# A change to a kernel

A Trainium2 kernel in raw Bass. Each change is traced through the code before it is run; then its result is given, and at the end why.

## The inputs

From the reference program:

~~~python
kernel_name = 'mk_macaron_d1_jaxref_r8_2928b3'
~~~

The reference program's inputs, by name, type and shape:

~~~text
L0_attn_hidden_states: float32 [8, 256, 128]
L0_attn_Wq: float32 [128, 128]
L0_attn_Wk: float32 [128, 128]
L0_attn_Wv: float32 [128, 128]
L0_attn_conv_q: float32 [128, 4]
L0_attn_conv_k: float32 [128, 4]
L0_attn_conv_v: float32 [128, 4]
L0_attn_Wb: float32 [128, 4]
L0_attn_fir_s: float32 [128, 3]
L0_attn_fir_m: float32 [128, 15]
L0_attn_fir_l: float32 [128, 64]
L0_attn_gW1: float32 [2688, 256]
L0_attn_gb1: float32 [256]
L0_attn_gW2: float32 [256, 20]
L0_attn_gb2: float32 [20]
L0_attn_log_tau: float32 [4]
L0_attn_eps_logit: float32 [4, 5]
L0_attn_norm_w: float32 [32]
L0_attn_Wo: float32 [128, 128]
L0_ffn_w1_w: float32 [512, 128]
L0_ffn_w1_s: float32 [512]
L0_ffn_w2_w: float32 [512, 128]
L0_ffn_w2_s: float32 [512]
L0_ffn_h1_w: float32 [512, 512]
L0_ffn_h1_s: float32 [512]
L0_ffn_h2_w: float32 [512, 512]
L0_ffn_h2_s: float32 [512]
L0_ffn_w3_w: float32 [128, 512]
L0_ffn_w3_s: float32 [128]
~~~

## The kernel

This version passes the check below. Parts that the changes do not touch are left out, as marked.

~~~python
from contextlib import ExitStack
import concourse.bass as bass
from concourse import mybir
ALU = mybir.AluOpType
ACT = mybir.ActivationFunctionType
AX_X = mybir.AxisListType.X
F32 = mybir.dt.float32
F32R = mybir.dt.float32r
B, L, D, H, P = 8, 256, 128, 4, 5
DH = D // H
HID = 512
KT = HID // 128
TILE = 512
NT = B * L // TILE
NCH = L // DH
TAPS = 4
PAD = 4
HIST, WIN = 64, 96
# ... lines 19 to 25 stand in the diff
    s += [("mean", f, 0), ("mean", f, 1)]
    s += [("turn", 2, 1)] if last else [("flag", f, 0), ("scan", f, 1)]
    s += [("var", f, 0), ("var", f, 1)]
    for a in range(0, NT, 2):
        b = a + 1
        more = a + 2 < NT
        if more and not last:
            s += [("up", f, a), ("flag", f, 1), ("up", f, b), ("in", f, a + 2), ("in", f, b + 2)]
# ... lines 34 to 52 left out
FIR_ORDER = (0, 1, 4, 5, 8, 9, 12, 13, 10, 11, 14, 15, 2, 3, 6, 7)
def sums(q):
    return [(k, 2, q) for k in ("r1", "r2", "r3")]
def att_steps():
    s = []
    for t in range(2):
        s += [("qkv", 2, t), ("mean", 2, t + 2), ("window", 2, 2 * t), ("window", 2, 2 * t + 1),
              ("var", 2, t + 2), ("sumsq", 2, t)]
# ... lines 61 to 90 stand in the diff
    return RING_A.get(kind, 0), RING_D.get(kind, 0)
def before(kinds, weight=lambda s: 1):
    out, n = {}, 0
    for s in STEPS:
        out[s] = n
# ... lines 96 to 98 left out
ANY = {s[0] for s in STEPS}
A_AT, _ = before(ANY, lambda s: ring_of(s)[0])
D_AT, _ = before(ANY, lambda s: ring_of(s)[1])
LAYERS = ("up", "hid1", "hid2")
SET_AT, _ = before(LAYERS)
USED_AT, _ = before(("hid1", "hid2", "down"))
USERS = [s for s in STEPS if s[0] in ("hid1", "hid2", "down")]
# ... lines 106 to 124 stand in the diff
    with ctx:
        def sb(name, shape, dt=F32, c=ctx):
            return c.enter_context(nc.sbuf_tensor(name, shape, dt))
        def sem(name):
            return ctx.enter_context(nc.semaphore(name))
        ps_a = [ctx.enter_context(nc.psum_tensor(f"ps_a{i}", [128, 512], F32)) for i in range(NRING)]
        ps_d = ctx.enter_context(nc.psum_tensor("ps_d", [128, NRING, 512], F32))
# ... lines 132 to 137 left out
        eye = sb("eye", [128, DH])
# ... lines 139 to 145 left out
        vec = sb("vec", [128, 56])
        ct = ExitStack()
        toep = sb("toep", [128, 2, H, WIN, 8], F32, ct)
        ct.close()
        wst_1 = sb("w_in1", [128, 6144])
# ... lines 151 to 164 left out
        arena = sb("arena", [128, ARENA], F32, c2)
        xnp = sb("xnp", [128, 2, B, PAD + L], F32R, c2)
        c2.close()
        c3 = ExitStack()
        acts.append(sb("acts1", [128, 3, 2, KT, TILE], F32R, c3))
        sb("small1", [128, AO["xt"] - AO["small"]], F32, c3)
        w_f.append(sb("w_f1", [128, 5632], F32R, c3))
        gbuf_1 = sb("gbuf1", [128, 4, TILE], F32, c3)
# ... lines 173 to 179 stand in the diff
        c3.close()
        def at(name, *shape):
            n = 1
            for s in shape:
                n *= s
            v = arena[:, AO[name]:AO[name] + n]
            if len(shape) == 1:
                return v
            names = "abcdef"[:len(shape)]
            return v.rearrange(f"p ({' '.join(names)}) -> p {' '.join(names)}", **dict(zip(names, shape)))
# ... lines 190 to 198 left out
        kq = at("kq", 2, 16, 128)
        kn = at("kn", 16, 128)
        vb = at("vb", 16, 128)
        vpad = at("vpad", B, HIST + L)
        vt = [at(f"vt{g}", 128, 32) for g in range(G)]
        alt = [at("alt", G, H, NCH, 3, DH)[:, 1 - g] for g in range(G)]
        xt = at("xt", G, H, NCH, DH)
# ... lines 206 to 219 stand in the diff
        o_sq = at("osq", DH, DH)
        o_c = at("oc", 2 * TILE)
        sm = at("small", 1536)
        qs = at("qs", 10, TILE)
        sq_p = at("sq", 2, DH, DH)
        lg = [at("lg", 2 * TILE), at("paths", G, P, 2 * TILE)[:, 1, 0]]
# ... lines 226 to 232 stand in the diff
        x_dram = d["x"].rearrange("(a j p) c -> a p j c", j=4, p=128)
        out_dram = out.rearrange("(a j p) c -> a p j c", j=4, p=128)
        tflat = toep[:, :, :, :, :].rearrange("p a h d x -> p (a h d x)")
        taps = tflat[:, 0:1536]
        proj = tflat[:, 1536:2048].rearrange("p (i n) -> p i n", i=4)
# ... lines 238 to 244 left out
        ms, var, rt, t2 = (sm[:, 704 + 32 * k:736 + 32 * k] for k in range(4))
# ... lines 246 to 248 left out
        def vc(name, i=0, n=1):
            return vec[:, V[name] + i:V[name] + i + n]
# ... lines 251 to 259 left out
        def x_ready(e, f, t):
            if f == 0:
                e.wait_ge(S["act_a"], A_AT[("in", 0, t)] + 1)
            elif f == 2:
                e.wait_ge(S["dve_d"], D_AT[("down", 0, t)] + 1)
            else:
                e.wait_ge(S["dve_d"], D_AT[("wo", 2, t)] + 1)
        def part_entry(e, f):
            if f == 2:
                e.wait_ge(S["dve_d"], D_AT[("down", 0, NT - 1)] + 1)
# ... lines 270 to 279 left out
        def load_weights(e, stage, first, second, rest):
            e.dma_start(stage[:, 0:512], d["w1"]).then_inc(first, 16)
            e.dma_start(stage[:, 512:1024], d["w2"]).then_inc(first, 16)
# ... lines 283 to 289 left out
                rows = bass.AP(d["fir"].tensor, d["fir"].offset + (4 * h + grp) * 384 * 8, [[24, WIN], [8, WIN], [1, 8]])
# ... lines 291 to 293 left out
        def _(e):
# ... lines 295 to 300 left out
            e.dma_start(taps, d["taps"].to_broadcast([128, 1536])).then_inc(S["ld_proj"], 16)
# ... lines 302 to 304 left out
            for pair in range(2):
                if pair:
                    e.wait_ge(S["pe_a"], A_AT[("gsum", 0, 0)] + 1)
                for h2 in range(2):
                    r = D + 128 * (2 * pair + h2)
                    src = bass.AP(d["gW1"].tensor, d["gW1"].offset + r * 2 * D,
                                  [[2 * D, 128], [HID * 2 * D, P], [1, 2 * D]])
                    e.dma_start(g_rows[:, h2], src).then_inc(S["ld_gate"], 16)
            e.wait_ge(S["conv_round"], 1)
            e.wait_ge(S["mask_done"], 1)
            load_toep(e, 0)
            load_toep(e, 1)
            e.wait_ge(S["pe_d"], D_AT[("gram", 2, 1)] + H)
            for grp, last_use in ((2, 1), (3, 5), (0, 11), (1, 15)):
                e.wait_ge(S["pe_a"], A_AT[("fir", 2, last_use)] + 1)
                load_toep(e, grp)
            e.wait_ge(S["pe_a"], A_AT[("logit", 2, 1)] + 1)
            load_weights(e, w_in[1], S["ld_w2"], S["ld_h2"], S["ld_h2"])
            for t in range(NT):
                e.wait_ge(S["act_a"], A_AT[("out", 1, t)] + 1)
                e.dma_start(out_dram[t], store[t]).then_inc(S["st_out"], 16)
            e.wait_ge(S["st_out"], 16 * NT)
        @blk.gpsimd
        def _(e):
            step = [0]
            def own(ins):
                step[0] += 1
                ins.then_inc(S["pool_step"], 1)
                e.wait_ge(S["pool_step"], step[0])
            own(e.memset(vc("lneps"), LN_EPS))
            e.memset(vc("rt0"), 0.0).then_inc(S["eps_set"], 1)
# ... lines 336 to 341 left out
            e.tensor_tensor(cent_w[:, :], ident[:, :], mean_w[:, :], ALU.subtract).then_inc(S["consts"], 1)
# ... lines 343 to 347 left out
            for which, op in ((0, ALU.is_gt), (1, ALU.is_ge)):
                own(e.affine_select(out=mtmp[:, which], in_=mtmp[:, which], compare_op=op, fill=0.0,
                                    base=0, pattern=[[1, 128]], channel_multiplier=-1))
            for q in range(4):
# ... lines 352 to 357 stand in the diff
            own(e.memset(xnp[:, 0, :, 0:PAD].bitcast(F32), 0.0))
            e.memset(xnp[:, 1, :, 0:PAD].bitcast(F32), 0.0).then_inc(S["xn_pad"], 1)
            part_entry(e, 2)
            own(e.memset(vpad[:, :, 0:HIST], 0.0))
            e.memset(vec[:, 54:55], 0.0).then_inc(S["pad_zero"], 1)
            e.wait_ge(S["dve_xn"], VAR_AT[("var", 2, NT - 1)] + 1)
            own(e.memset(at("tinv0", DH * DH), 0.0))
            e.memset(at("tinv0", DH * DH)[:, 0:DH * DH:DH + 1], 1.0).then_inc(S["eye_done"], 1)
            e.wait_ge(S["pe_a"], A_AT[("qkv", 2, NT - 1)] + 4)
# ... lines 367 to 385 stand in the diff
            def own(ins):
                step[0] += 1
                ins.then_inc(S["act_step"], 1)
            def settle():
                e.wait_ge(S["act_step"], step[0])
            e.dma_start(vec[:, 0:NVEC], d["vec"]).then_inc(S["ld_vec"], 16)
            e.wait_ge(S["eps_set"], 1)
            own(e.activation(vc("rt0"), vc("lneps"), ACT.Abs_reciprocal_sqrt))
            def numbers():
# ... lines 395 to 398 left out
                own(e.activation(vc("eeps", 0, P), vc("epsl", 0, P), ACT.Exp, scale=-1.0))
                settle()
                e.activation(vc("lntau"), vc("etau"), ACT.Ln, bias=1.0).then_inc(S["vec_act"], 1)
            def squares(q):
                p, g = STATS[q]
                if q >= 2:
                    e.wait_ge(S["dve_stat"], q - 1)
                if p == 4:
# ... lines 407 to 413 stand in the diff
            def late(kind, i):
                if kind == "soft":
                    e.wait_ge(S["dve_sub"], i + 1)
                    e.activation(ex5[:, i], ex5[:, i], ACT.Exp).then_inc(S["act_exp"], 1)
                    preload(ACT.Gelu if i else ACT.Abs_reciprocal_sqrt)
                elif kind == "osq":
                    r = slice(HB * (i % 2), HB * (i % 2) + HB)
                    e.wait_ge(S["summed"], i if i else 1)
                    e.activation(o_sq[:, r], paths[0][:, i // 2, r], ACT.Square).then_inc(S["act_osq"], 1)
                elif kind == "rms":
                    e.wait_ge(S["dve_ms"], i + 1)
                    e.activation(rt, var, ACT.Abs_reciprocal_sqrt).then_inc(S["act_rms"], 1)
                    preload(ACT.Gelu if i else ACT.Sqrt)
            for s in STEPS:
                kind, f, i = s
                a, dd = A_AT[s], D_AT[s]
# ... lines 430 to 433 left out
                if kind == "in":
                    e.wait_ge(S["pe_a"], a + 1)
                    e.activation(tile(x_t, i), bank[:, :], ACT.Copy).then_inc(S["act_a"], 1)
# ... lines 437 to 439 left out
                elif kind == "gsum":
                    r = slice(64 * i, 64 * i + 64)
                    e.wait_ge(S["pe_a"], a + 1)
                    e.activation(gate_s[r, :], bank[r, 0:2 * D], ACT.Copy).then_inc(S["act_a"], 1)
                elif kind == "mean":
# ... lines 445 to 447 left out
                    e.wait_ge(S["pe_d"], dd + 1)
                    e.activation(lnb[f]["sq"][:, i % 2], ps_d[:, dd % NRING], ACT.Square).then_inc(S["act_sq"], 1)
# ... lines 450 to 459 left out
                elif kind == "up":
# ... lines 461 to 464 left out
                    for m in range(KT + 1):
                        if m < KT:
# ... lines 467 to 470 left out
                            e.activation(gbuf[f][:, gi % 4], ps_a[(a + m) % NRING][:, :], ACT.Silu,
                                         scale=vc("s1", m)).then_inc(S["act_a"], 1)
# ... lines 473 to 501 left out
                elif kind == "qkv":
# ... lines 503 to 507 left out
                    for w in range(4):
                        e.wait_ge(S["pe_a"], a + w + 1)
                        src = ps_a[(a + w) % NRING][:, :]
                        if w == 2:
                            e.activation(vpad[:, 2 * i:2 * i + 2, HIST:HIST + L],
                                         src.rearrange("p (b t) -> p b t", b=2), ACT.Silu).then_inc(S["act_a"], 1)
                        elif w == 3:
                            e.activation(qs[:, 4 + k2], src, ACT.Tanh, scale=0.5).then_inc(S["act_a"], 1)
                        else:
                            e.activation(qs[:, 2 * w + k2], src, ACT.Silu).then_inc(S["act_a"], 1)
                    e.wait_ge(S["act_a"], a + 2)
                    for w in range(2):
                        e.activation(qs[:, 6 + 2 * w + k2], qs[:, 2 * w + k2], ACT.Square).then_inc(S["act_ss"], 1)
                elif kind == "sumsq":
                    for w in range(2):
                        y = ny[:, 2 * w + i % 2]
                        e.wait_ge(S["pe_d"], dd + w + 1)
                        own(e.activation(y, ps_d[:, (dd + w) % NRING], ACT.Abs_reciprocal_sqrt, bias=vc("l2eps")))
                        settle()
                        e.activation(qs[:, 6 + 2 * w + i % 2], y, ACT.Square, scale=0.5 ** 0.5).then_inc(S["act_nt"], 1)
                elif kind in ("window", "token"):
                    e.wait_ge(S["pe_a"], a + 1)
                    if kind == "window":
                        e.activation(vt[i // 8][0:WIN, :, 4 * (i % 8):4 * (i % 8) + 4],
                                     bank[0:WIN, :].rearrange("p (w c) -> p c w", w=4), ACT.Copy
                                     ).then_inc(S["act_a"], 1)
                    else:
                        g, n = i % 4 // 2, 4 * (i % 2)
                        dst = (alt[g][:, :, n:n + 4, 2], vk[:, g, :, n:n + 4, 0], vk[:, g, :, n:n + 4, 1])[i // 4]
                        e.activation(dst.rearrange("p h n c -> p n h c"),
                                     bank[:, :].rearrange("p (n h c) -> p n h c", n=4, h=H), ACT.Copy
                                     ).then_inc(S["act_a"], 1)
                elif kind == "fir":
                    e.wait_ge(S["pe_a"], a + 1)
                    c = 8 * (i // 4) + 4 * (i % 2)
# ... lines 543 to 548 stand in the diff
                                 ).then_inc(S["act_a"], 1)
                elif kind == "bo":
                    e.wait_ge(S["pe_a"], a + 1)
                    e.activation(bo[:, i // 4, :, i % 4].rearrange("p n x c -> p n (x c)"),
                                 bank[:, :].rearrange("p (n c) -> p n c", n=NCH), ACT.Copy).then_inc(S["act_a"], 1)
                elif kind == "sq":
                    squares(i)
                    if i == LAST_STAT[0]:
# ... lines 557 to 563 stand in the diff
                    e.wait_ge(S["ld_h2"], 48)
                    e.activation(w_f[1][:, :], w_in[1][:, 0:5632], ACT.Copy).then_inc(S["w2_round"], 1)
                elif kind == "gate":
                    if i >= 2:
                        e.wait_ge(S["pe_a"], A_AT[("logit", 2, i - 2)] + 1)
                    for m in range(2):
                        e.wait_ge(S["pe_a"], a + m + 1)
                        e.activation(hid[i // 2][:, i % 2, m], ps_a[(a + m) % NRING][:, :], ACT.Gelu,
                                     bias=vc("gb1", m)).then_inc(S["act_a"], 1)
                    if i == 3:
                        preload(ACT.Silu)
                elif kind == "logit":
                    if i == 0:
                        e.wait_ge(S["nums"], 1)
                    if i == 2:
                        e.wait_ge(S["o_turned"], 1)
                    e.wait_ge(S["pe_a"], a + 1)
                    e.activation(tile(lg[i // 2], i % 2), bank[:, :], ACT.Identity, bias=vc("gbt"), scale=vc("itau")
                                 ).then_inc(S["act_a"], 1)
                    if i == 1:
                        preload(ACT.Exp)
                elif kind == "addmix":
                    e.wait_ge(S["pe_a"], a + 1)
                    src = bank[:, :].rearrange("p (t c) -> p t c", c=DH)
                    own(e.activation(paths[0][:, i, 0:HB], src, ACT.Copy))
                    e.activation(o_sq[:, 0:HB], src, ACT.Square).then_inc(S["act_a"], 1)
                elif kind in ("soft", "osq", "rms"):
                    late(kind, i)
                elif kind == "out":
                    e.wait_ge(S["pe_a"], a + 1)
                    e.activation(store[i], bank[:, :].rearrange("p (j c) -> p j c", j=4), ACT.Copy
                                 ).then_inc(S["act_a"], 1)
        @blk.tensor
        def _(e):
            def take_a(n):
                if n >= NRING:
                    e.wait_ge(S["act_a"], n - NRING + 1)
                return ps_a[n % NRING]
            def take_d(n):
                if n >= NRING:
                    e.wait_ge(S["dve_d"], n - NRING + 1)
                return ps_d[:, n % NRING]
# ... lines 606 to 620 left out
            def up(s, low):
# ... lines 622 to 627 left out
            def down(s, low):
# ... lines 629 to 652 left out
            def wo(i):
                e.wait_ge(S["o_turned"], i // 2 + 1)
                e.matmul(take_d(D_AT[("wo", 2, i)]), wo_w[:, :], tile(o_c, i % 2), start=True, stop=True).then_inc(S["pe_d"], 1)
            def sumsq(i):
# ... lines 657 to 661 left out
            for s in STEPS:
                kind, f, i = s
                a, dd = A_AT[s], D_AT[s]
# ... lines 665 to 721 left out
                elif kind in ("window", "token"):
# ... lines 723 to 726 left out
                    if kind == "window" and i % 4 == 0:
                        e.wait_ge(S["act_a"], A_AT[("qkv", 2, i // 4)] + 3)
# ... lines 729 to 736 left out
                    last.then_inc(S["pe_a"], 1)
                elif kind == "gram":
                    e.wait_ge(S["dve_nrm"], NT * (i + 1) // 2)
                    for h in range(H):
# ... lines 741 to 748 left out
                        last.then_inc(S["pe_d"], 1)
                elif kind == "fir":
                    grp, half = i // 4, i // 2 % 2
                    if i == FIR_ORDER[8 * half]:
                        e.wait_ge(S["act_a"], A_AT[("window", 2, 8 * half + 7)] + 1)
                    if i % 2 == 0:
                        e.wait_ge(S[f"ld_t{grp % 2}"], 64 * (3 - grp // 2 if half else 1 + grp // 2))
                    bank = take_a(a)
                    for c4 in range(4):
                        dl = 4 * (i % 2) + c4
                        for h in range(H):
                            last = e.matmul(bank[32 * h:32 * h + 32, WIN * c4:WIN * c4 + WIN],
# ... lines 761 to 770 stand in the diff
                            r = slice(32 * b, 32 * b + 32)
                            last = e.matmul(bank[r, 64 * n:64 * n + 64], xt[r, g, h, n],
                                            vk[r, g, h, n].rearrange("p x c -> p (x c)"), start=True, stop=True)
                    last.then_inc(S["pe_a"], 1)
                elif kind in ("aq", "bo"):
                    g, b = i // 4, i % 4
                    e.wait_ge(S["act_a"], A_AT[("yy", 2, 4 * g + 3)] + 1)
# ... lines 778 to 783 left out
                    last.then_inc(S["pe_d" if kind == "aq" else "pe_a"], 1)
                elif kind == "rec":
                    g, n = i // NCH, i % NCH
                    if n == 1:
                        e.wait_ge(S["dve_d"], D_AT[("aq", 2, 4 * g + 3)] + 1)
                    e.wait_ge(S["state"], (NCH - 1) * g + n)
                    bank = take_d(dd)
# ... lines 791 to 798 stand in the diff
                    for m in range(2):
                        c = slice(128 * m, 128 * m + 128)
                        bank = take_a(a + m)[:, :]
                        for n, (hw, hx) in enumerate(((0, 0), (0, 1), (1, 0))):
                            e.matmul(bank.rearrange("p (b t) -> p b t", b=2), gate_x[:, hw, c],
                                     xnp[:, hx, 2 * i:2 * i + 2, PAD:PAD + L], start=n == 0, stop=False)
                        e.matmul(bank, gate_s[:, c], tile(st_t, i), start=False, stop=True).then_inc(S["pe_a"], 1)
                elif kind == "logit":
# ... lines 807 to 809 left out
                    for m in range(2):
                        e.wait_ge(S["act_a"], A_AT[("gate", 2, i)] + m + 1)
                        last = e.matmul(bank, gate_2[:, m, :], hid[i // 2][:, i % 2, m], start=m == 0, stop=m == 1)
                    last.then_inc(S["pe_a"], 1)
                elif kind == "addmix":
# ... lines 815 to 818 left out
                    last.then_inc(S["pe_a"], 1)
                elif kind == "wo" and i < 2:
                    wo(i)
                elif kind == "out":
                    e.wait_ge(S["dve_d"], D_AT[("down", 1, i)] + 1)
# ... lines 824 to 826 left out
                    last.then_inc(S["pe_a"], 1)
        @blk.vector
        def _(e):
            step = [0]
            def own(ins):
                step[0] += 1
                ins.then_inc(S["dve_step"], 1)
            def settle():
                e.wait_ge(S["dve_step"], step[0])
            def numbers():
                e.wait_ge(S["vec_act"], 1)
                own(e.tensor_scalar(vc("mtau"), vc("ltau"), 0.0, 0.5, ALU.max, ALU.add))
                own(e.tensor_scalar(vc("epsd", 0, P), vc("eeps", 0, P), 1.0, 5.0, ALU.add, ALU.mult))
                settle()
                own(e.tensor_tensor(vc("mtau"), vc("mtau"), vc("lntau"), ALU.add))
# ... lines 842 to 872 left out
            def late(kind, i):
                if kind == "wo":
                    dd = D_AT[("wo", 2, i)]
                    e.wait_ge(S["pe_d"], dd + 1)
                    e.tensor_tensor(tile(x_t, i), tile(x_t, i), ps_d[:, dd % NRING], ALU.add).then_inc(S["dve_d"], 1)
# ... lines 878 to 900 left out
                elif kind == "mul":
                    g, r = i // 2, slice(HB * (i % 2), HB * (i % 2) + HB)
                    w = pr5[:, g, r].rearrange("p t c -> p c t").unsqueeze(3).to_broadcast([128, P, HB, DH])
                    if i == 0:
                        e.tensor_tensor(pall[:, :, g, r], pall[:, :, g, r], w, ALU.mult).then_inc(S["mixed"], 1)
                    else:
                        own(e.tensor_tensor(pall[:, :, g, r], pall[:, :, g, r], w, ALU.mult))
                elif kind == "add":
# ... lines 909 to 914 left out
                    e.tensor_tensor(paths[0][:, g, r], paths[0][:, g, r], paths[4][:, g, r], ALU.add
                                    ).then_inc(S["summed"], 1)
                elif kind == "rms":
                    if i == 0:
                        e.wait_ge(S["act_a"], A_AT[("addmix", 2, 0)] + 1)
                    e.wait_ge(S["act_osq"], (1, 3)[i])
                    own(e.tensor_reduce(ms, o_sq, AX_X, ALU.add))
                    settle()
                    e.tensor_scalar(var, ms, 1.0 / DH, RMS_EPS, ALU.mult, ALU.add).then_inc(S["dve_ms"], 1)
                elif kind == "scale":
# ... lines 925 to 930 left out
                    settle()
                    own(e.tensor_tensor(paths[0][:, i], paths[0][:, i], rt.unsqueeze(2).to_broadcast([128, DH, DH]),
                                        ALU.mult))
                    settle()
                    if i:
                        e.wait_ge(S["pe_d"], D_AT[("wo", 2, 1)] + 1)
                    e.transpose(o_c.rearrange("p (x t) -> p t x", t=DH), paths[0][:, i].rearrange("p t c -> p (t c)")
# ... lines 938 to 954 stand in the diff
                if s in ENTRY:
                    part_entry(e, ENTRY[s])
                if kind == "mean":
                    pass
                elif kind == "var":
# ... lines 960 to 966 left out
                    if s == ("var", 2, 0):
                        e.wait_ge(S["pe_a"], A_AT[("up", 0, NT - 1)] + KT)
                        e.wait_ge(S["pe_d"], D_AT[("up", 0, NT - 1)] + KT)
# ... lines 970 to 972 left out
                    else:
                        if i >= 2:
                            e.wait_ge(S["pe_d"], D_AT[("up", f, i - 2)] + KT)
# ... lines 976 to 978 left out
                    e.tensor_tensor(lo, u, hi.bitcast(F32), ALU.subtract).then_inc(S["dve_xn"], 1)
                elif kind == "up":
                    j = SET_AT[s]
                    set_free(e, j)
                    for m in range(KT + 1):
                        if m < KT:
                            e.wait_ge(S["pe_d"], dd + m + 1)
                            e.wait_ge(S["act_a"], a + m + 1)
                            if KT * j + m >= 2:
                                e.wait_ge(S["dve_lo"], KT * j + m - 1)
# ... lines 989 to 1007 left out
                elif kind in ("hid1", "hid2"):
                    j = SET_AT[s]
                    for m in range(KT):
                        e.wait_ge(S["act_a"], a + m + 1)
                        e.tensor_tensor(acts[f][:, j % 3, 1, m], gbuf[f][:, (KT * j + m) % 4],
                                        acts[f][:, j % 3, 0, m].bitcast(F32), ALU.subtract).then_inc(S["dve_lo"], 1)
# ... lines 1014 to 1018 left out
                elif kind == "down":
                    e.wait_ge(S["pe_d"], dd + 1)
                    if f == 1 and i >= 2:
                        e.wait_ge(S["pe_a"], A_AT[("out", 1, i - 2)] + 1)
                    e.scalar_tensor_tensor(out=fin[:, i % 2] if f == 1 else tile(x_t, i), in0=ps_d[:, dd % NRING],
                                           scalar=vc("s3h"), in1=tile(x_t, i), op0=ALU.mult, op1=ALU.add
                                           ).then_inc(S["dve_d"], 1)
                elif kind == "sumsq":
                    k2 = i % 2
                    e.wait_ge(S["act_a"], A_AT[("qkv", 2, i)] + 4)
# ... lines 1029 to 1034 left out
                    for w in range(2):
                        src, t, y = qs[:, 2 * w + k2], qs[:, 6 + 2 * w + k2], ny[:, 2 * w + k2]
                        e.wait_ge(S["act_nt"], 2 * i + w + 1)
                        refine(ps_d[:, (dd + w) % NRING], t, y, src, src, L2_EPS,
                               [chunked(kq[:, 1] if w == 0 else kn, i)[:, b] for b in range(2)],
                               lambda ap: [plain(ap)[:, b] for b in range(2)], 1, dd + w + 1)
                    settle()
                    e.tensor_tensor(chunked(kq[:, 0], i), chunked(kn, i), plain(qs[:, 4 + k2]), ALU.mult
                                    ).then_inc(S["dve_nrm"], 1)
# ... lines 1044 to 1072 stand in the diff
                                vpad[:, 4 * i:4 * i + 4, HIST:HIST + L].rearrange("p b (w t) -> p t b w", t=DH)
# ... lines 1074 to 1090 stand in the diff
                    parts = slice(0, 2 if n < NCH - 1 else 1)
                    e.tensor_tensor(bo[:, g, n, :, parts], bo[:, g, n, :, parts], ps_d[:, dd % NRING, 0:256].rearrange(
# ... lines 1093 to 1099 stand in the diff
                                bo[:, i, :, :, 0].rearrange("p n b t -> p t b n")).then_inc(S["path3"], 1)
                elif kind in ("r1", "r2", "r3"):
                    p, g = STATS[i]
# ... lines 1103 to 1126 stand in the diff
                    late(kind, i)
                elif kind == "wo" and i < 2:
                    late(kind, i)
_OUT = (B * L, D)
def lay_out(x):
# ... lines 1132 to 1135 left out
    fir = np.zeros((D, 128, 3), np.float32)
# ... lines 1137 to 1143 left out
    vec = [cols("L0_ffn_w1_s"), cols("L0_ffn_w2_s"), cols("L0_ffn_h1_s"), cols("L0_ffn_h2_s"), cols("L0_ffn_w3_s"),
# ... lines 1145 to 1166 left out
~~~

## The check

Each version is built for the chip and then run in the instruction-level simulator with its race detector on. The run must end, and the outputs must be finite and agree with the reference within bounds. A version can fail by a data race, a semaphore race, a deadlock, NaN or inf, wrong values, a read of memory that it has not written, or a refusal by the build. The simulator fills memory that was never written with NaN and refuses most reads of bytes that still belong to an earlier tile. The race detector takes semaphore waits and drains, with what follows from them, as order. Queue order serves between TensorE's matmuls and transposes, except in the row-tile case below; on another engine it does not order a compute instruction's write after an earlier compute instruction's read, whatever the distance. It also counts as data races, when nothing orders them, two engines on one PSUM bank and 32-partition quadrant, reads included; two matmuls from different row tiles of one tiling mode into one bank and quadrant; and two Pool instructions in which different Q7 cores both read or both write the same 16 partitions, the cores being counted from each operand's start partition. A wait on an engine's compute instruction covers its earlier compute instructions. Most reads of SBUF or PSUM bytes last written under another tensor's name are refused, padding included.

## Change 1, to the kernel above

~~~diff
--- before.py
+++ after.py
@@ -19,7 +19,7 @@
 LN_EPS, L2_EPS, RMS_EPS = 1e-5, 1e-6, 1e-5
 HB, G = DH // 2, 2
 NRING = 4
-SPLIT = 4
+SOLVED = (4, 6, 9, 12, HB - 1)
 def ffn_steps(f):
     last = f == 1
     s = [] if last else [("in", f, 0), ("in", f, 1), ("scan", f, 0)]
@@ -61,30 +61,31 @@
     s += [("qkv", 2, 2), ("window", 2, 4), ("window", 2, 5), ("sumsq", 2, 2), ("qkv", 2, 3), ("gram", 2, 0), ("lmat", 2, 0),
           ("window", 2, 6), ("window", 2, 7), ("solve", 2, 0), ("sumsq", 2, 3)]
     fir = [("fir", 2, i) for i in FIR_ORDER]
-    s += fir[0:4] + [("gram", 2, 1), ("lmat", 2, 1), ("solve", 2, 2), ("xt", 2, 0)]
-    s += [("token", 2, i) for i in (0, 1, 4, 5, 8, 9, 2, 3, 6, 7, 10, 11)]
-    s += [("window", 2, i) for i in range(8, 16)] + fir[4:12]
-    s += [("yy", 2, k) for k in range(4)] + [("turn4", 2, 0), ("turn4", 2, 1), ("sq", 2, 0), ("sq", 2, 1)] + sums(0)
-    s += [("aq", 2, 0), ("r1", 2, 1), ("aq", 2, 1), ("r2", 2, 1), ("aq", 2, 2), ("r3", 2, 1), ("aq", 2, 3), ("sq", 2, 2),
-          ("bo", 2, 0), ("bo", 2, 1), ("sq", 2, 3), ("bo", 2, 2), ("bo", 2, 3)] + sums(2) + [("r1", 2, 3), ("first", 2, 0)]
-    beside = {1: [fir[12], ("r2", 2, 3)], 2: [fir[13], ("r3", 2, 3), ("sq", 2, 4)], 3: [fir[14], ("r1", 2, 4)],
-              4: [fir[15], ("numbers", 2, 0)], 5: [("r2", 2, 4)], 6: [("r3", 2, 4)], 7: []}
+    s += fir[0:4] + [("solve", 2, 1), ("gram", 2, 1), ("lmat", 2, 1)]
+    s += [("token", 2, i) for i in (0, 1, 4, 5, 8, 9)] + [("zz", 2, k) for k in range(4)]
+    s += [("turn4", 2, 0)] + [("ww", 2, k) for k in range(4)] + [("turn4", 2, 1), ("r1", 2, 0), ("numbers", 2, 0)]
+    s += [("yy", 2, k) for k in range(4)] + [("token", 2, 10), ("token", 2, 11), ("r2", 2, 0)]
+    s += [("aq", 2, k) for k in range(4)] + [("bo", 2, k) for k in range(4)] + [("first", 2, 0)]
+    beside = {1: [("token", 2, 2), ("token", 2, 3)], 2: [("token", 2, 6), ("token", 2, 7), ("xt", 2, 1)],
+              3: [("window", 2, i) for i in range(8, 12)], 4: [("window", 2, i) for i in range(12, 16)] + [("sq", 2, 0)],
+              5: [fir[4], ("r3", 2, 0)], 6: [fir[5], ("sq", 2, 1), ("r1", 2, 1)], 7: [fir[6], ("r2", 2, 1)]}
     for n in range(1, NCH):
         s += [("rec", 2, n)] + beside[n]
-    s += [("turn3", 2, 0), ("sq", 2, 5), ("xt", 2, 1)] + [("yy", 2, k) for k in range(4, 8)] + sums(5) + [("turn", 2, 0)]
-    s += [("sq", 2, 6), ("sq", 2, 7), ("aq", 2, 4), ("aq", 2, 5), ("gate", 2, 0), ("gate", 2, 1)] + sums(6) + sums(7)
-    s += [("aq", 2, 6), ("aq", 2, 7), ("sq", 2, 8), ("logit", 2, 0), ("logit", 2, 1), ("r1", 2, 8), ("r2", 2, 8)]
-    s += [("bo", 2, b) for b in range(4, 8)]
+    s += [("turn3", 2, 0), fir[7], ("sq", 2, 2), ("r3", 2, 1)] + [("zz", 2, k) for k in range(4, 8)] + sums(2)
+    s += [("sq", 2, 3), ("ww", 2, 4), ("ww", 2, 5), ("ww", 2, 6), ("ww", 2, 7)] + [("yy", 2, k) for k in range(4, 8)] + sums(3)
+    s += [("sq", 2, 4)] + fir[8:10] + sums(4) + [("sq", 2, 5)] + [("bo", 2, k) for k in range(4, 8)] + sums(5) + fir[10:12]
+    s += [("turn", 2, 0)] + [("aq", 2, k) for k in range(4, 8)]
     half = [None] + [("rec", 2, NCH + n) for n in range(1, NCH)]
-    s += [("lturn", 2, 0), ("soft", 2, 0), ("round", 2, 0), ("r3", 2, 8), ("prob", 2, 0), ("mul", 2, 0), ("first", 2, 1),
-          half[1], ("addmix", 2, 0), ("mul", 2, 1), half[2], ("add", 2, 1), ("osq", 2, 1), half[3], ("rms", 2, 0),
-          half[4], ("scale", 2, 0), half[5], ("wo", 2, 0), half[6], ("wo", 2, 1), half[7], ("turn3", 2, 1), ("sq", 2, 9)]
-    s += sums(9)
+    s += [("first", 2, 1), ("gate", 2, 0), half[1], ("gate", 2, 1), half[2], ("logit", 2, 0), half[3], fir[12], ("logit", 2, 1),
+          fir[13], ("lturn", 2, 0), ("soft", 2, 0)] + fir[14:16] + [("sq", 2, 6), ("sq", 2, 7), half[4], ("round", 2, 0),
+          ("prob", 2, 0), ("mul", 2, 0), half[5], ("mul", 2, 1), ("addmix", 2, 0), ("add", 2, 1), ("osq", 2, 1), half[6]]
+    s += sums(6) + [("rms", 2, 0), half[7], ("sq", 2, 8)] + sums(7) + [("scale", 2, 0), ("turn3", 2, 1), ("wo", 2, 0), ("wo", 2, 1)]
+    s += [("sq", 2, 9)] + sums(8) + sums(9)
     return s
 STEPS = ffn_steps(0) + att_steps() + ffn_steps(1)
 RING_A = {"in": 1, "flag": 1, "gsum": 1, "up": KT, "hid1": KT, "hid2": KT, "out": 1, "qkv": 4, "window": 1, "token": 1, "fir": 1,
-          "yy": 1, "bo": 1, "gate": 2, "logit": 1, "addmix": 1}
-RING_D = {"mean": 1, "var": 1, "up": KT, "down": 1, "sumsq": 2, "gram": H, "aq": 1, "rec": 1,
+          "zz": 1, "yy": 1, "bo": 1, "gate": 2, "logit": 1, "addmix": 1}
+RING_D = {"mean": 1, "var": 1, "up": KT, "down": 1, "sumsq": 2, "gram": H, "ww": 1, "aq": 1, "rec": 1,
           "wo": 1}
 def ring_of(step):
     kind, _, i = step
@@ -106,19 +107,20 @@
 NORM_AT, _ = before(("mean",))
 VAR_AT, _ = before(("var",))
 UP_AT, _ = before(("up",))
-STATS = ((4, 0), (0, 0), (1, 0), (2, 0), (4, 1), (3, 0), (0, 1), (1, 1), (2, 1), (3, 1))
+STATS = ((4, 0), (4, 1), (0, 0), (1, 0), (2, 0), (3, 0), (0, 1), (1, 1), (2, 1), (3, 1))
 LAST_STAT = (5, 9)
 FILL = {("up", 1, 1): [("lturn", 1)], ("up", 1, 2): [("soft", 1)], ("hid1", 0, 0): [("prob", 1)], ("hid1", 0, 1): [("mul", 2)],
         ("hid1", 0, 3): [("mul", 3)], ("hid1", 1, 0): [("add", 2)], ("hid1", 1, 1): [("osq", 2), ("add", 3)],
         ("hid1", 1, 3): [("osq", 3), ("rms", 1)], ("hid2", 0, 1): [("scale", 1)], ("hid2", 1, 1): [("wo", 2), ("wo", 3)]}
 V = dict(s1=0, s2=4, g1=8, g2=12, s3=16, norm=17, ltau=18, gb2=19, gb1=20, epsl=22,
          atau=28, gbt=28, etau=29, eeps=30, lntau=35, s3h=36, itau=37, eps=38, rest=43, l2eps=44, lneps=45, rmseps=46,
-         mtau=47, rt0=55, epsd=48)
+         mtau=47, rt0=55, epsd=48, top=27)
 NVEC = 27
 ARENA = 38912
 AO = dict(qs=0, ny=8960, kn=16384, vb=18432, kq=20480, ln=30208, vpad=34816,
-          vk=0, bo=0, yu=4096, lmat0=32768, tinv0=33792, lmat1=6144, tinv1=7168, ssb=22016, alt=8192, vt0=24576, vt1=16384, aq1=19968, xt=14336, paths=24576,
-          sq=36864, st=34816, stt=4096, hid=6144, hid0=16384, lg=18432, pl=4096, small=12288,
+          vk=0, bo=0, yu=4096, lmat0=32768, tinv0=33792, lmat1=6144, tinv1=7168, ssb0=14336, ssb1=6144, alt=8192,
+          vt0=24576, vt1=16384, aq=20480, xt=14336, paths=24576,
+          sq=35840, st0=37888, st1=34816, stt=4096, hid=6144, hid0=14336, lg=0, pl=4096, small=12288,
           osq=23552, oc=36864)
 def program(nc, d, out):
     ctx = ExitStack()
@@ -173,7 +175,7 @@
         sb("gap2", [128, 512], F32, c3)
         hbuf_1 = sb("hbuf1", [128, 2, TILE], F32, c3)
         fin = sb("fin", [128, 2, TILE], F32, c3)
-        sb("paths1", [128, AO["st"] - AO["paths"]], F32, c3)
+        sb("paths1", [128, AO["vpad"] - AO["paths"]], F32, c3)
         xn_1 = sb("xn1", [128, 2, 2, TILE], F32R, c3)
         iobuf_1 = sb("iobuf1", [128, 3, 4, 128], F32, c3)
         xn_f.append(xn_1)
@@ -206,14 +208,15 @@
         vk = at("vk", G, H, NCH, 2, DH)
         yu = at("yu", G, H, NCH, 2 * DH)
         bo = at("bo", G, NCH, 4, 2, DH)
-        s_sb = at("ssb", G, 4, DH)
-        aqs = (at("alt", G * H * NCH, 3, DH)[:, :, 0].rearrange("p (b n x) t -> p b n x t", b=4, n=NCH),
-               at("aq1", 4, NCH, 2, DH))
+        s_sb = [at(f"ssb{g}", 4, DH) for g in range(G)]
+        aqs = at("aq", 4, NCH, 2, DH)
         lmat, tinv = ([at(f"{name}{g}", DH, DH) for g in range(G)] for name in ("lmat", "tinv"))
-        tmp_d, tmp_p = (at("xt", G, DH * DH)[:, g, 0:256] for g in range(G))
+        lblk, tblk = ([arena[:, AO[f"{name}{g}"]:AO[f"{name}{g}"] + 2 * HB * (DH + 1)].rearrange("p (a x) -> p a x", a=2)
+                       [:, :, 0:HB * DH].rearrange("p a (i c) -> p a i c", c=DH) for g in range(G)] for name in ("lmat", "tinv"))
+        tmp_d, tmp_p = (at("xt", G, DH * DH)[:, g, 0:128] for g in range(G))
         pall = at("paths", G, P, DH, DH)[:, ::-1].rearrange("p g a t c -> p a g t c")
         paths = [pall[:, p] for p in range(P)]
-        st = at("st", G, DH, 32)
+        st = [at(f"st{g}", DH, 32) for g in range(G)]
         st_t = at("stt", B * L)
         hid = [at("hid0", 2, 2, TILE), at("hid", 2, 2, TILE)]
         pl = [at("pl", DH, 32), at("osq", DH, 32)]
@@ -226,7 +229,7 @@
         names = ("ld_x ld_x2 ld_up ld_hid ld_vec ld_proj ld_gate ld_late ld_w2 ld_t0 ld_t1 st_out "
                  "consts eps_set mask_done ld_h1 low_seen up_round h1_round hid_round w2_round conv_round vec_act "
                  "pe_a act_a pe_d dve_d dve_lo act_hi act_sq act_t dve_xn xn_pad pad_zero "
-                 "act_ss act_nt dve_nrm eye_done l_turned pool_inv inv_done path4 state act_l nums summed act_osq "
+                 "act_ss act_nt dve_nrm eye_done l_turned cut pool_inv inv_done path4 state act_l nums summed act_osq "
                  "st_zero act_stat dve_stat act_norm path3 st_turned ld_h2 act_exp dve_sub mixed dve_ms act_rms "
                  "o_turned dve_step act_step pool_step").split()
         S = {n: sem(n) for n in names}
@@ -352,6 +355,9 @@
                 own(e.tensor_copy(mask[32 * q:32 * q + 32], mtmp[32 * q:32 * q + 32, :, 32 * q:32 * q + 32]))
                 own(e.tensor_copy(eye[32 * q:32 * q + 32], ident[32 * q:32 * q + 32, 32 * q:32 * q + 32]))
             own(e.tensor_copy(pick[:, 16:20], head_w[:, 0:128:32]))
+            own(e.memset(vc("top"), 0.0))
+            for q in range(4):
+                own(e.memset(vec[32 * q:32 * q + HB, V["top"]:V["top"] + 1], 1.0))
             e.tensor_scalar(pick[:, 16:19], pick[:, 16:19], 1.0 / DH, None, ALU.mult).then_inc(S["mask_done"], 1)
             e.wait_ge(S["pe_a"], A_AT[("up", 0, NT - 1)] + KT)
             e.wait_ge(S["pe_d"], D_AT[("up", 0, NT - 1)] + KT)
@@ -367,19 +373,22 @@
             own(e.memset(at("tinv1", DH * DH), 0.0))
             own(e.memset(at("tinv1", DH * DH)[:, 0:DH * DH:DH + 1], 1.0))
             e.wait_ge(S["l_turned"], 1)
-            e.wait_ge(S["inv_done"], 1)
-            for j in range(DH - 1):
-                k = DH - 1 - j
-                shape = [128, k, j + 1]
-                sub = tinv[1][:, j + 1:DH, 0:j + 1]
-                prod = tmp_p[:, 0:k * (j + 1)].rearrange("p (i c) -> p i c", i=k)
-                own(e.tensor_tensor(prod, lmat[1][:, j + 1:DH, j:j + 1].to_broadcast(shape),
-                                    tinv[1][:, j:j + 1, 0:j + 1].to_broadcast(shape), ALU.mult))
+            e.memset(alt[0][:, :, :, 0, 0:HB], 0.0).then_inc(S["cut"], 1)
+            own(e.memset(st[0][:, :, 4 * P:32], 0.0))
+            e.wait_ge(S["l_turned"], 2)
+            for j in range(HB - 1):
+                k = HB - 1 - j
+                shape = [128, 2, k, j + 1]
+                sub = tblk[1][:, :, j + 1:HB, 0:j + 1]
+                prod = tmp_p[:, 0:2 * k * (j + 1)].rearrange("p (a i c) -> p a i c", a=2, i=k)
+                own(e.tensor_tensor(prod, lblk[1][:, :, j + 1:HB, j:j + 1].to_broadcast(shape),
+                                    tblk[1][:, :, j:j + 1, 0:j + 1].to_broadcast(shape), ALU.mult))
                 own(e.tensor_tensor(sub, sub, prod, ALU.subtract))
             e.memset(vec[:, 53:54], 0.0).then_inc(S["pool_inv"], 1)
+            e.memset(alt[1][:, :, :, 0, 0:HB], 0.0).then_inc(S["cut"], 1)
             e.wait_ge(S["path4"], G)
             e.wait_ge(S["pe_a"], A_AT[("window", 2, 15)] + 1)
-            e.memset(st[:, :, :, 4 * P:32], 0.0).then_inc(S["st_zero"], 1)
+            e.memset(st[1][:, :, 4 * P:32], 0.0).then_inc(S["st_zero"], 1)
         @blk.scalar
         def _(e):
             step = [0]
@@ -407,7 +416,9 @@
                     e.wait_ge(S["path4"], G)
                 if p == 3:
                     e.wait_ge(S["path3"], g + 1)
-                e.activation(sq_p[:, q % 2], paths[p][:, g], ACT.Square).then_inc(S["act_stat"], 1)
+                if p < 3:
+                    e.wait_ge(S["act_a"], A_AT[("fir", 2, FIR_ORDER[8 * g + 7])] + 1)
+                e.activation(sq_p[:, (q + 1) % 2], paths[p][:, g], ACT.Square).then_inc(S["act_stat"], 1)
             def preload(table):
                 settle()
                 own(e.activation(vc("rt0"), vc("lneps"), table))
@@ -543,6 +554,10 @@
                     dst = pall[:, 0:3, i // 2 % 2, :, c:c + 4][:, :, ::-1, :]
                     e.activation(dst, bank[:, 0:384].rearrange("p (c t f) -> p f t c", c=4, t=DH), ACT.Copy
                                  ).then_inc(S["act_a"], 1)
+                elif kind == "zz":
+                    e.wait_ge(S["pe_a"], a + 1)
+                    e.activation(yu[:, i // 4, i % 4].rearrange("p n c -> p (n c)"), bank[:, :], ACT.Identity,
+                                 scale=vc("top")).then_inc(S["act_a"], 1)
                 elif kind == "yy":
                     e.wait_ge(S["pe_a"], a + 1)
                     e.activation(yu[:, i // 4, i % 4].rearrange("p n c -> p (n c)"), bank[:, :], ACT.Copy
@@ -557,7 +572,7 @@
                         preload(ACT.Sqrt)
                 elif kind == "turn":
                     e.wait_ge(S["dve_stat"], LAST_STAT[i] + 1)
-                    e.activation(st[:, i, :, 3:4 * P:4], st[:, i, :, 1:4 * P:4], ACT.Sqrt).then_inc(S["act_norm"], 1)
+                    e.activation(st[i][:, :, 3:4 * P:4], st[i][:, :, 1:4 * P:4], ACT.Sqrt).then_inc(S["act_norm"], 1)
                     preload(ACT.Abs_reciprocal_sqrt if i else ACT.Gelu)
                 elif kind == "round":
                     e.wait_ge(S["ld_w2"], 32)
@@ -761,10 +776,24 @@
                                             vt[half][0:WIN, DH * h + 8 * grp + dl, :], toep[0:WIN, grp % 2, h, :, dl],
                                             start=True, stop=True)
                     last.then_inc(S["pe_a"], 1)
-                elif kind == "yy":
+                elif kind == "ww":
                     g, h = i // 4, i % 4
-                    e.wait_ge(S["inv_done"], g + 1)
-                    e.wait_ge(S["act_a"], A_AT[("token", 2, 11)] + 1)
+                    e.wait_ge(S["cut"], g + 1)
+                    e.wait_ge(S["act_a"], A_AT[("zz", 2, i)] + 1)
+                    bank = take_d(dd)
+                    for n in range(NCH):
+                        for b in range(4):
+                            r = slice(32 * b, 32 * b + 32)
+                            last = e.matmul(bank[r, 64 * n:64 * n + 64], alt[g][r, h, n, 0], yu[r, g, h, n],
+                                            start=True, stop=True)
+                    last.then_inc(S["pe_d"], 1)
+                elif kind in ("zz", "yy"):
+                    g, h = i // 4, i % 4
+                    if kind == "zz":
+                        e.wait_ge(S["inv_done"], g + 1)
+                        e.wait_ge(S["act_a"], A_AT[("token", 2, (9, 7)[g])] + 1)
+                    else:
+                        e.wait_ge(S["dve_d"], D_AT[("ww", 2, i)] + 1)
                     bank = take_a(a)
                     for n in range(NCH):
                         for b in range(4):
@@ -791,8 +820,8 @@
                     for b in range(4):
                         for h in range(H):
                             r = slice(32 * h, 32 * h + 32)
-                            last = e.matmul(bank[r, 64 * b:64 * b + 64].rearrange("p (x t) -> p x t", x=2), s_sb[r, g, b],
-                                            aqs[g][r, b, n], start=True, stop=True)
+                            last = e.matmul(bank[r, 64 * b:64 * b + 64].rearrange("p (x t) -> p x t", x=2), s_sb[g][r, b],
+                                            aqs[r, b, n], start=True, stop=True)
                     last.then_inc(S["pe_d"], 1)
                 elif kind == "gate":
                     e.wait_ge(S["st_turned"], i // 2 + 1)
@@ -938,17 +967,19 @@
                                 ).then_inc(S["o_turned"], 1)
             def substitute(first, last):
                 for j in range(first, last):
-                    k = DH - 1 - j
-                    shape = [128, k, j + 1]
-                    sub = tinv[0][:, j + 1:DH, 0:j + 1]
-                    prod = tmp_d[:, 0:k * (j + 1)].rearrange("p (i c) -> p i c", i=k)
-                    settle()
-                    own(e.tensor_tensor(prod, lmat[0][:, j + 1:DH, j:j + 1].to_broadcast(shape),
-                                        tinv[0][:, j:j + 1, 0:j + 1].to_broadcast(shape), ALU.mult))
+                    k = HB - 1 - j
+                    shape = [128, 2, k, j + 1]
+                    sub = tblk[0][:, :, j + 1:HB, 0:j + 1]
+                    prod = tmp_d[:, 0:2 * k * (j + 1)].rearrange("p (a i c) -> p a i c", a=2, i=k)
+                    settle()
+                    own(e.tensor_tensor(prod, lblk[0][:, :, j + 1:HB, j:j + 1].to_broadcast(shape),
+                                        tblk[0][:, :, j:j + 1, 0:j + 1].to_broadcast(shape), ALU.mult))
                     settle()
                     own(e.tensor_tensor(sub, sub, prod, ALU.subtract))
-                if last == DH - 1:
-                    settle()
+            def turn_inverse(i):
+                settle()
+                e.transpose(xt[:, i].rearrange("p h n t -> p t (h n)"), tinv[i].rearrange("p i j -> p (i j)")
+                            ).then_inc(S["inv_done"], 1)
             for s in STEPS:
                 kind, f, i = s
                 a, dd = A_AT[s], D_AT[s]
@@ -1044,29 +1075,30 @@
                 elif kind == "gram":
                     mk = mask[:, 1].unsqueeze(1).to_broadcast([128, NCH, DH])
                     for h in range(H):
+                        if i and h == H - 1:
+                            turn_inverse(0)
                         e.wait_ge(S["act_l"], H * i + h + 1)
                         e.tensor_tensor(alt[i][:, h, :, 1], ps_d[:, (dd + h) % NRING].rearrange(
                             "p (n a t) -> p n a t", n=NCH, a=2)[:, :, 1], mk, ALU.mult).then_inc(S["dve_d"], 1)
-                        if i:
-                            substitute(SPLIT + h, SPLIT + h + 1)
+                        if i and h < H - 1:
+                            substitute(SOLVED[h + 1], SOLVED[h + 2])
                 elif kind == "lmat":
-                    turned = e.transpose(lmat[i].rearrange("p i j -> p (i j)"),
-                                         alt[i][:, :, :, 0, :].rearrange("p h n t -> p t (h n)"))
-                    if i:
-                        turned.then_inc(S["l_turned"], 1)
-                    else:
-                        own(turned)
+                    e.transpose(lmat[i].rearrange("p i j -> p (i j)"),
+                                alt[i][:, :, :, 0, :].rearrange("p h n t -> p t (h n)")).then_inc(S["l_turned"], 1)
                 elif kind == "solve":
                     if i == 0:
                         e.wait_ge(S["eye_done"], 1)
-                        substitute(0, SPLIT)
+                        e.wait_ge(S["l_turned"], 1)
+                        substitute(0, SOLVED[0])
                     else:
-                        substitute(SPLIT + H, DH - 1)
+                        substitute(SOLVED[0], SOLVED[1])
                 elif kind == "xt":
-                    if i:
-                        e.wait_ge(S["pool_inv"], 1)
-                    e.transpose(xt[:, i].rearrange("p h n t -> p t (h n)"), tinv[i].rearrange("p i j -> p (i j)")
-                                ).then_inc(S["inv_done"], 1)
+                    e.wait_ge(S["pool_inv"], 1)
+                    turn_inverse(i)
+                elif kind == "ww":
+                    v = vk[:, i // 4, i % 4].rearrange("p n x c -> p (n x c)")
+                    e.wait_ge(S["pe_d"], dd + 1)
+                    e.tensor_tensor(v, v, ps_d[:, dd % NRING], ALU.subtract).then_inc(S["dve_d"], 1)
                 elif kind == "turn4":
                     e.wait_ge(S["inv_done"], 1)
                     e.transpose(paths[4][:, i].rearrange("p t c -> p (t c)"),
@@ -1074,17 +1106,15 @@
                                 ).then_inc(S["path4"], 1)
                 elif kind == "aq":
                     g, b = i // 4, i % 4
-                    if i == 0:
-                        e.wait_ge(S["l_turned"], 1)
                     e.wait_ge(S["pe_d"], dd + 1)
                     src = ps_d[:, dd % NRING].rearrange("p (n x t) -> p n x t", n=NCH, x=2)[:, 1:NCH]
-                    own(e.tensor_tensor(aqs[g][:, b, 1:NCH, 1], eye[:, :].unsqueeze(1).to_broadcast([128, NCH - 1, DH]),
+                    own(e.tensor_tensor(aqs[:, b, 1:NCH, 1], eye[:, :].unsqueeze(1).to_broadcast([128, NCH - 1, DH]),
                                         src[:, :, 1], ALU.subtract))
-                    e.tensor_tensor(aqs[g][:, b, 1:NCH, 0], kq[:, 1, NCH * g + 1:NCH * g + NCH, 32 * b:32 * b + 32],
+                    e.tensor_tensor(aqs[:, b, 1:NCH, 0], kq[:, 1, NCH * g + 1:NCH * g + NCH, 32 * b:32 * b + 32],
                                     src[:, :, 0], ALU.subtract).then_inc(S["dve_d"], 1)
                 elif kind == "first":
                     e.wait_ge(S["act_a"], A_AT[("bo", 2, 4 * i + 3)] + 1)
-                    e.transpose(s_sb[:, i].rearrange("p b c -> p (b c)"), bo[:, i, 0, :, 1]).then_inc(S["state"], 1)
+                    e.transpose(s_sb[i].rearrange("p b c -> p (b c)"), bo[:, i, 0, :, 1]).then_inc(S["state"], 1)
                 elif kind == "rec":
                     g, n = i // NCH, i % NCH
                     e.wait_ge(S["pe_d"], dd + 1)
@@ -1093,7 +1123,7 @@
                         "p (b x c) -> p b x c", b=4, x=2)[:, :, parts], ALU.add).then_inc(S["dve_d"], 1)
                     if n < NCH - 1:
                         e.wait_ge(S["dve_d"], dd + 1)
-                        e.transpose(s_sb[:, g].rearrange("p b c -> p (b c)"), bo[:, g, n, :, 1]).then_inc(S["state"], 1)
+                        e.transpose(s_sb[g].rearrange("p b c -> p (b c)"), bo[:, g, n, :, 1]).then_inc(S["state"], 1)
                 elif kind == "turn3":
                     e.wait_ge(S["dve_d"], dd)
                     e.transpose(paths[3][:, i].rearrange("p t c -> p (t c)"),
@@ -1103,24 +1133,24 @@
                     if p < 3 and kind == "r1":
                         e.wait_ge(S["act_a"], A_AT[("fir", 2, FIR_ORDER[8 * g + 7])] + 1)
                     elif kind == "r1":
-                        if i == 0:
-                            e.wait_ge(S["pe_a"], A_AT[("window", 2, 15)] + 1)
                         e.wait_ge(S["path4" if p == 4 else "path3"], g + 1)
+                    if g and kind == "r1":
+                        e.wait_ge(S["pe_a"], A_AT[("window", 2, 15)] + 1)
                     if kind == "r1":
-                        own(e.tensor_reduce(st[:, g, :, 4 * p], paths[p][:, g], AX_X, ALU.add))
+                        own(e.tensor_reduce(st[g][:, :, 4 * p], paths[p][:, g], AX_X, ALU.add))
                     elif kind == "r2":
-                        own(e.tensor_reduce(st[:, g, :, 4 * p + 2], paths[p][:, g], AX_X, ALU.add,
+                        own(e.tensor_reduce(st[g][:, :, 4 * p + 2], paths[p][:, g], AX_X, ALU.add,
                                             apply_absolute_value=True))
                     else:
                         e.wait_ge(S["act_stat"], i + 1)
-                        e.tensor_reduce(st[:, g, :, 4 * p + 1], sq_p[:, i % 2], AX_X, ALU.add
+                        e.tensor_reduce(st[g][:, :, 4 * p + 1], sq_p[:, (i + 1) % 2], AX_X, ALU.add
                                         ).then_inc(S["dve_stat"], 1)
                 elif kind == "turn":
                     e.wait_ge(S["st_zero"], 1)
                     e.wait_ge(S["act_norm"], i + 1)
                     settle()
                     e.transpose(tile2(st_t, i).rearrange("p (x t) -> p t x", t=DH),
-                                st[:, i].rearrange("p t c -> p (t c)")).then_inc(S["st_turned"], 1)
+                                st[i].rearrange("p t c -> p (t c)")).then_inc(S["st_turned"], 1)
                 elif kind == "numbers":
                     numbers()
                 elif kind in ("lturn", "soft", "prob", "mul", "add", "rms", "scale"):
~~~

### Trace

**Step 1. Inventory of the hunks, in order.**
- `SPLIT` becomes `SOLVED = (4, 6, 9, 12, 15)`.
- The attention step list is rewritten. It adds `zz` and `ww`, spreads tokens, windows and `fir` over the recurrence, and puts `scale 0` before `sums(8)`.
- `RING_A` gains `zz`; `RING_D` gains `ww`.
- `STATS` is permuted. `V` gains `top=27`.
- `AO` moves `ssb0/1`, `aq`, `sq`, `st0/1`, `hid0` and `lg`.
- The padding `paths1` is sized by `vpad`. `s_sb`, `st` and `aqs` become new views. `lblk`/`tblk` are block views, and `tmp_d`/`tmp_p` shrink to 128 words.
- Semaphore `cut` is added.
- Pool fills `vc("top")`, clears half of alt slot 0, and inverts 16x16 blocks.
- ScalarE: `squares` waits on `fir` and uses `sq_p[:, (q + 1) % 2]`; `zz` evacuates with scale `top`.
- TensorE: `ww`, `zz` and `yy`, plus `rec` on the new views.
- VectorE: blockwise `substitute`, `turn_inverse`, `ww` subtraction, and the new `st` and `sq_p` indices.

**Step 2. Block inversion.** `lblk` slices 2*16*33 = 1056 words and splits them into two runs of 528. Block a=1 starts at 528 = row 16, column 16. Its last used element is 528 + 15*32 + 15 = 1023, inside the 1024-word matrix. At j=0 the product takes 2*15*1 = 30 words; at j=7 it takes 2*8*8 = 128, exactly `tmp_d`; at j=14 it takes 30. VectorE runs j 0..3 in `solve 0`, 4..5 in `solve 1`, then 6..8, 9..11 and 12..14 in `gram 1`, and `turn_inverse(0)` follows at h=3. That is all 15 trips, with a `settle()` before each read.

**Step 3. `l_turned` and `cut`.** The two `lmat` transposes bring `l_turned` to 1, then 2. Pool waits for 1, clears `alt[0]` slot 0, then waits for 2 before reading `lmat[1]`. Its second clear follows that wait too. TensorE's `wait_ge(S["cut"], g + 1)` matches increments 1 and 2, both from Pool. No increment of another engine can meet them.

**Step 4. New vector cell.** `top` is column 27, outside the `vec[:, 0:27]` load. Pool writes all of it, then ones on 16 partitions at 0, 32, 64 and 96, before `mask_done`. ScalarE's `zz` follows TensorE's wait on `inv_done`. The inverse needs `eye_done`, which Pool raises after its `own` waits on those writes. The scale is initialised and ordered.

**Step 5. Does `aq` destroy operands?** `aq` covers 20480..22528, which is `kq[0]`. Tokens 2, 3, 6 and 7 come after `aq 0..3`. Do they read it? The token sources are left out (lines 723 to 736), so this is not decided. Tokens 10 and 11 are placed before `aq`, which fits `kq[0]` being the source of tokens 8..11. Nothing printed shows a fault.

**Step 6. `ssb` and `xt`.** `ssb0` is 14336..14464, inside `xt[0]`. `first 0` waits for ScalarE's `bo 3`, whose matmuls follow `yy 0..3` on TensorE; those are the last readers of `xt[0]`. `xt 1` writes 15360..16384, apart from it. `ssb1` at 6144 lies in `yu[1]`. The `aq 4..7` matmuls come after `bo 4..7`, but VectorE waits `pe_d` in `aq 7` before `first 1`. Ordered.

**Step 7. `vt1`, `lg`, `hid0`.** `vt1` covers 16384..20480 (`kn`, `vb`). Window 8 follows ScalarE's evacuation of token 7, which waited for its TensorE reads. `lg` at 0..1024 overlays `bo[0]`, whose last reader `turn3 0` precedes `turn 0` on VectorE; `gate 0` waits `st_turned`, and `logit 0` follows. `hid0` at 14336..16384 is behind the same wait.

**Step 8. `st` and `vpad`.** `vpad` is 34816..37376. `st1` is 34816..35840; the first write to it is `r1 1`, which waits `path4` 2 and then `pe_a` of window 15. `st0` is 37888..38912, ending exactly at ARENA.

**Step 9. `sq`.** `sq` covers 35840..37888: half 0 is 35840..36864 and half 1 is 36864..37888. `sq 0` uses half 1, over the tail of `vpad`. ScalarE has passed window 15's `pe_a` and waits `path4` 2. Later halves are guarded by `dve_stat` ≥ q - 1: `sq 2` waits 1, `sq 8` waits 7.

**Step 10. Who else uses half 1?** `oc=36864` is unchanged, and `o_c = at("oc", 2 * TILE)` covers 36864..37888. This is precisely half 1. Which square is live when `scale 0` writes `o_c`? The list ends `sums(6)`, `rms 0`, `rec 15`, `sq 8`, `sums(7)`, `scale 0`, `turn3 1`, `wo 0`, `wo 1`, `sq 9`, `sums(8)`, `sums(9)`. `sq 8` uses (8+1)%2 = 1, so its squares go to 36864..37888. `scale 0` transposes into the same words, and only then does `r3 8` reduce `sq_p[:, 1]`. The old layout had `sq` at 36864 and ran `sums(8)` before `scale 0`; `sq 9` then sat at 37888, clear of `oc`.

**Step 11. Is the pair ordered?** ScalarE runs `rms 0`, then `sq 8` after `dve_stat` ≥ 7, which `r3 6` supplies. Before `scale 0`, VectorE's last statistic wait is `r3 7`: `wait_ge(S["act_stat"], 8)`, met by `sq 7`. `act_stat` 9 is awaited only in `r3 8`, after the transpose. The `fir` wait in `r1 7` names an instruction before `sq 8`. The statistic `rt` from `rms 0` also precedes `sq 8` on ScalarE, so a wait on it would not cover `sq 8`. Lines 925 to 930 of `scale` are left out; the printed lines hold no wait that orders the two writes. VectorE's write to `o_c` and ScalarE's write to `sq_p[1]` can therefore meet. TensorE's `wo` read of `o_c` waits only for `o_turned` and, through `take_d`, for its ring slot, and neither covers `sq 8`, so the ScalarE write is unordered with that read as well.

**Step 12. Remaining places.** The last square waits close without a cycle: `sq 2` asks for `fir[7]`, already evacuated, and `sq 6` for `fir[15]`, also ahead of it. `turn 0` needs `dve_stat` 6, supplied by `sums(5)`, which comes before it. The `ww` and `zz` ring slots are consumed in step order on both sides.

**Step 13. Weighing.** The forecast rests on the overlap of `o_c` with square buffer half 1. Even a hidden wait in `scale` would leave `r3 8` summing the transposed output, hence wrong values. On the printed lines, two engines write the same 1024 words with nothing between them, so the race detector should object first. The token sources of step 5 remain a smaller doubt.

Verdict before the run: it fails with a data race (chance of passing: 6 in 100).

### Result

The version failed with a data race.

~~~text
RaceCondition: Single-core race (core 0)
WRITE(w_in1) without proper synchronization with prior op READ(toep) which is PE instruction #2576, but this WRITE is only synchronized with PE instructions through #2575. The current op is SDMA packets on HWDGE queue of SP (qSPDynamicHW) engines 0,1,2,3,4,5,6,7,8,9,10,11,12,13,14,15 (#42 on engine 0).
Prior Instruction I-4771 :  PE Matmult wait:S[act_a]>=141 out=[dt.float32@ps_a0_set:[[512, 32], [1, 96]]] in=[dt.float32@toep_set+4:[[6144, 96], [8, 96]], dt.float32@arena_set+16512:[[38912, 96], [1, 32]]] start_tensor_calc=True stop_tensor_calc=True tile_size=(128, 32) tile_position=(0, 0) 
Current Instruction I-103 :  SP DMACopy wait:S[pe_a]>=144 out=[dt.float32@w_in1_set:[[6144, 128], [1, 512]]] in=[dt.float32@in_w1_set:[[512, 128], [1, 512]]] queue=qSPDynamicHW mode=Copy oob_is_err=True cce_op=AluOpType.bypass single_packet=False ant_dge_precooked=True  update:S[ld_w2]+=16
~~~

## Trying a fix

The SP DMA that loads `w_in1` waits for `pe_a` >= 144. `w_in1` is allocated after `ct.close()`, so it takes the bytes of `toep`. PE instruction #2576, with wait `act_a` >= 141, is the `take_a(144)` of `fir` 3: its `vt` offset 16512 is row 4 and its `toep` offset is 4. The new list puts `fir[13:16]`, that is 3, 6 and 7, after `logit 1`, whose count SP still awaits. The wait must cover the last reader, `FIR_ORDER[-1]`; naming it also covers `logit 1` and keeps the new order. Steps 10 and 11 found a second stale reuse: `scale 0` writes `o_c` while `sq 8` fills the same words. Scaling after `r3 8` cures it; `sq 9` uses the other half.

~~~diff
--- before.py
+++ after.py
@@ -80,6 +80,6 @@
           fir[13], ("lturn", 2, 0), ("soft", 2, 0)] + fir[14:16] + [("sq", 2, 6), ("sq", 2, 7), half[4], ("round", 2, 0),
           ("prob", 2, 0), ("mul", 2, 0), half[5], ("mul", 2, 1), ("addmix", 2, 0), ("add", 2, 1), ("osq", 2, 1), half[6]]
-    s += sums(6) + [("rms", 2, 0), half[7], ("sq", 2, 8)] + sums(7) + [("scale", 2, 0), ("turn3", 2, 1), ("wo", 2, 0), ("wo", 2, 1)]
-    s += [("sq", 2, 9)] + sums(8) + sums(9)
+    s += sums(6) + [("rms", 2, 0), half[7], ("sq", 2, 8)] + sums(7) + [("turn3", 2, 1), ("sq", 2, 9)]
+    s += sums(8) + [("scale", 2, 0), ("wo", 2, 0), ("wo", 2, 1)] + sums(9)
     return s
 STEPS = ffn_steps(0) + att_steps() + ffn_steps(1)
@@ -322,5 +322,5 @@
                 e.wait_ge(S["pe_a"], A_AT[("fir", 2, last_use)] + 1)
                 load_toep(e, grp)
-            e.wait_ge(S["pe_a"], A_AT[("logit", 2, 1)] + 1)
+            e.wait_ge(S["pe_a"], A_AT[("fir", 2, FIR_ORDER[-1])] + 1)
             load_weights(e, w_in[1], S["ld_w2"], S["ld_h2"], S["ld_h2"])
             for t in range(NT):
~~~

The `pe_a` wait now covers every `toep` read, and `round` follows `fir` 7 on ScalarE, so no cycle arises. `r3 8` awaits `act_stat` 9 before `scale 0`, whose `settle()` after an `own` orders that read before the transpose. `sq 9` needs only `r3 7` and `turn3 1`, both earlier. Ring counts stay equal, as the moved steps keep the order of ring users. The left-out lines and the many moved arena regions may still hide a fault, so passing is only somewhat likelier than not. Chance of passing: 62 in 100.

The patched version passed the check.

The pass confirms the two hunks together; neither was run alone, and the patched version was not run on a chip. The new wait cures the reported race. The step move cures the overlap of `o_c` with square half 1, which no run had reported. It gives up `scale 0`, `wo 0` and `wo 1` ahead of `sq 9` and `sums(8)`, and the `w_in1` load now waits for three more `fir` steps. Putting `fir[13:16]` before `logit 1` is another place to mend the first.

## Why change 1 failed

A refill must be ordered after every earlier read of its bytes; for SP's DMA here that takes a wait which covers the last `fir` step that reads `toep`. The message applies this rule, and the Trainium skill's architecture page says that engines synchronise only through semaphores. Before the change `fir[12]` to `fir[15]` stood in `beside` at the recurrence, ahead of both logits, so the logit wait covered them.

A chip could overwrite taps of `fir` step 3 with `w1` before they are read, so harm is possible. Steps 6 and 7 read the other half of `toep`, words 3072 to 6143, which `w1` does not reach; the later loads into `w_in[1]`, which `round` reads up to word 5632, can.

The trace in hindsight. The result class was forecast rightly, but from a wrong cause. Step 1 noted `fir` being spread out, but no step tested SP's `load_weights` wait against the moved steps.

Step 13 is false: "the race detector should object first" to `o_c` against square half 1; the reported pair is `w_in1` against `toep`. Step 8 is inexact in calling `r1 1` the first write to `st1`: Pool's clear of `st[1]` stands behind the same two waits and may come first, which does no harm.

The overlap in steps 10 and 11 stands in the printed code, though its race rested on left-out lines of `scale`, and the failing run did not report it. The patched version lacks it: `sums(8)` precedes `scale 0`, and `sq 9` uses the half at 35840. Step 5 rested on unseen token sources; the pass supports it, since that order is unchanged.

To carry over. When a step list is reordered, check every wait that names one step as a stand-in for another's last read, including waits on a DMA queue whose lines the diff leaves alone but which refill an aliased buffer.
